# A change to a kernel

A Trainium2 kernel in raw Bass. Each change is traced through the code before it is run; then its result is given, and at the end why.

## The inputs

From the reference program:

~~~python
kernel_name = 'mk_gnn_resnorm_d2_gnn_r32_7a5b5e'
~~~

The reference program's inputs, by name, type and shape:

~~~text
x: float32 [625, 256]
src: int32 [20625]
dst: int32 [20625]
edge_attr_256: float32 [20625, 256]
edge_attr_64: float32 [20625, 64]
L0_gnn_We1: float32 [256, 512]
L0_gnn_be1: float32 [512]
L0_gnn_We2: float32 [512, 256]
L0_gnn_be2: float32 [256]
L0_gnn_Wn1: float32 [256, 512]
L0_gnn_bn1: float32 [512]
L0_gnn_Wn2: float32 [512, 256]
L0_gnn_bn2: float32 [256]
L0_gnn_eps: float32 [1]
L1_gnn_W1: float32 [320, 256]
L1_gnn_b1: float32 [256]
L1_gnn_W2: float32 [256, 256]
L1_gnn_b2: float32 [256]
L1_gnn_Wg: float32 [320, 256]
L1_gnn_bg: float32 [256]
L1_gnn_gamma: float32 [256]
L1_gnn_beta: float32 [256]
~~~

## The kernel

This version passes the check below. Parts that the changes do not touch are left out, as marked.

~~~python
from contextlib import ExitStack
import concourse.bass as bass
from concourse import mybir
F32 = mybir.dt.float32
F32R = mybir.dt.float32r
BF16 = mybir.dt.bfloat16
I32 = mybir.dt.int32
U32 = mybir.dt.uint32
ALU = mybir.AluOpType
ACT = mybir.ActivationFunctionType
AX = mybir.AxisListType
P = 128
NODES = 625
NT = 5
NP = NODES // NT
NHALF = (320, 305)
EDGES = 20625
BLK = 512
TPB = BLK // P
NBLK = -(-EDGES // BLK)
LAST_TILES = -(-(EDGES - (NBLK - 1) * BLK) // (2 * P)) * 2
TILES = (NBLK - 1) * TPB + LAST_TILES
FULL_TILES = EDGES // P
TAIL = EDGES - FULL_TILES * P
D = 256
KD = D // P
HID = 512
KH = HID // P
DE = 64
WIN = 64
NWIN = -(-NODES // WIN)
ACC = NODES + WIN - 1
LN_EPS = 1e-5
WARM_UP = 20
PAD_DST = -100000
LAG = 5
PAIRS = (NBLK - LAG) // 2 - 1
assert LAG + 2 * PAIRS == NBLK - 2 and 2 * DE == P and TPB == 4
def run_steps(eng, step, last, first=0, pairs=PAIRS):
    for b in range(first, LAG):
        step(b, b // 2, b % 2)
    with eng.Fori(0, pairs) as i:
        step(2 * i + LAG, i + LAG // 2, LAG % 2)
        step(2 * i + LAG + 1, i + (LAG + 1) // 2, (LAG + 1) % 2)
    for b in range(LAG + 2 * pairs, last + 1):
        step(b, b // 2, b % 2)
def at_least(b, k):
    return b >= k if isinstance(b, int) else True
def inside(b):
    return 0 <= b < NBLK if isinstance(b, int) else True
def tiles_of(b):
    return LAST_TILES if isinstance(b, int) and b == NBLK - 1 else TPB
def pairs_of(b):
    return tiles_of(b) // 2
def gnn_two_layers(nc, x, xT, src, dst, dst_first, efT, eaT, We1, be1, We2, be2, Wn1, bn1, Wn2, bn2, eps,
                   W1, b1, W2, b2, Wg, bg, gamma, beta, out):
    with ExitStack() as ctx:
        def sb(name, shape, dt=F32):
            return ctx.enter_context(nc.sbuf_tensor(name, shape, dt))
        def sem(name):
            return ctx.enter_context(nc.semaphore(name))
        def two(name):
            return [sem(name + "0"), sem(name + "1")]
        xtab = nc.dram_tensor("xtab", [NODES, D], F32, kind="Internal").ap()
        ptab = nc.dram_tensor("ptab", [NODES, 2 * D], F32, kind="Internal").ap()
# ... lines 66 to 74 left out
        wx = sb("wx", [P, KD, 2 * D])
        wn1 = sb("wn1", [P, KD, HID])
# ... lines 77 to 82 left out
        bn1c = sb("bn1c", [P, KH])
# ... lines 84 to 87 left out
        ones_f = sb("ones_f", [P, P])
        gamma_b = sb("gamma_b", [P, D])
        beta_b = sb("beta_b", [P, D])
        epsp1 = sb("epsp1", [P, 1])
        ident = sb("ident", [P, P])
        xn = sb("xn", [NP, NT, D])
        acc = sb("acc", [P, KD, ACC])
        hT = sb("hT", [P, KD, NODES])
        yn = sb("yn", [NP, NT, D])
        xb2 = yn
        x1 = sb("x1", [NP, NT, D])
        stats = sb("stats", [NP, NT, 6])
        mv = sb("mv", [NP, NT, 2])
        sd = sb("sd", [NP, NT])
        rstd = sb("rstd", [NP, NT])
        src_all = sb("src_all", [P, TILES], I32)
        src_slot = sb("src_slot", [P, 2, TPB], I32)
        turn = sb("turn", [1, 1])
        dst_i = sb("dst_i", [P, TILES], I32)
# ... lines 107 to 125 left out
        r1T = xg[:, :, :, :].rearrange("p a t d -> p (a t d)")[:, 0:KH * NODES].rearrange("p (k n) -> p k n", k=KH)
        pt = mf_gate[0:NP, :, :, :, :].rearrange("p g a t d -> p (g a t d)")[:, 0:NT * 2 * D].rearrange("p (t d) -> p t d", t=NT)
        onehot = sb("onehot", [P, 2, TPB, WIN], BF16)
        bank = [ctx.enter_context(nc.psum_tensor(f"bank{i}", [P, 512], F32)) for i in range(8)]
        s_we1, s_we2, s_w2, s_wp = sem("s_we1"), sem("s_we2"), sem("s_w2"), sem("s_wp")
        s_b2, s_small, s_x, s_idx, s_src, s_nodew = sem("s_b2"), sem("s_small"), sem("s_x"), sem("s_idx"), sem("s_src"), sem("s_nodew")
        s_xtab, s_ptab, s_out = sem("s_xtab"), sem("s_ptab"), sem("s_out")
        pool_const, dve_const = sem("pool_const"), sem("dve_const")
        hi_w, lo_w = sem("hi_w"), sem("lo_w")
        xb2_ready, prep, base_ps, off_ps, flag_ready = sem("xb2_ready"), sem("prep"), sem("base_ps"), sem("off_ps"), sem("flag_ready")
        L = [{n: sem(f"{n}_l{k}") for n in
# ... lines 137 to 140 left out
        gathered = [two("gathered_l0_"), two("gathered_l1_")]
        acc_zero, h0_ready, n1_mm, r1_done, n2_mm, y_done, ln, sq, x1_done = (sem(n) for n in (
            "acc_zero", "h0_ready", "n1_mm", "r1_done", "n2_mm", "y_done", "ln", "sq", "x1_done"))
        lnstep, xbn2_done = sem("lnstep"), sem("xbn2_done")
        b2z = sem("b2z")
        xt_mm, xt_done, p_mm, p_done, fin_mm, fin_done, res_done = (sem(n) for n in (
            "xt_mm", "xt_done", "p_mm", "p_done", "fin_mm", "fin_done", "res_done"))
        block = ctx.enter_context(nc.Block())
        def all_gathered(b, half):
            return 64 * half + 16 * tiles_of(b)
        def rows(w, n):
            return w.rearrange("(k p) n -> p k n", p=P)
        @block.sync
        def _(sp):
            def load0(b, half, q):
                if at_least(b, 2):
                    sp.wait_ge(L[0]["lo_done"], b - 1)
                sp.dma_start(raw[:, q, :, 0:tiles_of(b) * P], efT[:, :, bass.ds(b * BLK, tiles_of(b) * P)]).then_inc(loaded[0][q], 16)
            def load1(b, half, q):
                if at_least(b, 2):
                    sp.wait_ge(L[1]["lo_done"], b - 1)
                else:
                    sp.wait_ge(L[0]["lo_done"], NBLK)
                sp.dma_start(raw[0:DE, q, 0, 0:tiles_of(b) * P], eaT[:, bass.ds(b * BLK, tiles_of(b) * P)]).then_inc(loaded[1][q], 16)
                sp.dma_start(raw[DE:P, q, 0, 0:tiles_of(b) * P], eaT[:, bass.ds(b * BLK, tiles_of(b) * P)]).then_inc(loaded[1][q], 16)
            load0(0, 0, 0)
            sp.dma_start(we1_raw[:, :, :], rows(We1, HID)).then_inc(s_we1, 16)
            sp.dma_start(we2_raw[:, :, :], rows(We2, D)).then_inc(s_we2, 16)
            sp.dma_start(xn[:, :, :], x.rearrange("(t p) d -> p t d", p=NP)).then_inc(s_x, 16)
            sp.dma_start(be2b[:, :], be2.partition_broadcast(P)).then_inc(s_x, 16)
            load0(1, 0, 1)
            sp.wait_ge(xb2_ready, NT)
            sp.dma_start(xtab.rearrange("(t p) d -> p t d", p=NP), xb2[:, :, :]).then_inc(s_xtab, 16)
            load0(2, 1, 0)
            load0(3, 1, 1)
            sp.dma_start(w2_raw[:, :, :], rows(W2, D)).then_inc(s_w2, 16)
            for h in range(2):
                for g, w in enumerate((W1, Wg)):
                    sp.dma_start(wp_raw[h * DE:(h + 1) * DE, g * D:(g + 1) * D], w[D:D + DE, :]).then_inc(s_wp, 16)
            sp.wait_ge(pool_const, 2)
            for row in (0, 32):
                sp.dma_start(b2pad_raw[row:row + 1, :], b2).then_inc(s_b2, 16)
            for g, w in enumerate((W1, Wg)):
                sp.dma_start(wx[:, :, g * D:(g + 1) * D], rows(w[0:D, :], D)).then_inc(s_nodew, 16)
            sp.dma_start(wn1[:, :, :], rows(Wn1, HID)).then_inc(s_nodew, 16)
            sp.dma_start(wn2[:, :, :], rows(Wn2, D)).then_inc(s_nodew, 16)
            sp.dma_start(hT[:, :, :], rows(xT, NODES)).then_inc(s_nodew, 16)
            sp.dma_start(bn2b[:, :], bn2.partition_broadcast(NP)).then_inc(s_nodew, 16)
            sp.dma_start(bpb[:, 0:D], b1.partition_broadcast(NP)).then_inc(s_nodew, 16)
            sp.dma_start(bpb[:, D:2 * D], bg.partition_broadcast(NP)).then_inc(s_nodew, 16)
            sp.dma_start(gamma_b[:, :], gamma.partition_broadcast(P)).then_inc(s_nodew, 16)
            sp.dma_start(beta_b[:, :], beta.partition_broadcast(P)).then_inc(s_nodew, 16)
            run_steps(sp, load0, NBLK - 1, first=4)
            load1(0, 0, 0)
            load1(1, 0, 1)
            sp.wait_ge(p_done, NT)
            sp.dma_start(ptab.rearrange("(t p) d -> p t d", p=NP), pt[:, :, :]).then_inc(s_ptab, 16)
            run_steps(sp, load1, NBLK - 1, first=2)
            sp.wait_ge(res_done, NT)
            sp.dma_start(out.rearrange("(t p) d -> p t d", p=NP), yn[:, :, :]).then_inc(s_out, 16)
            sp.wait_ge(s_out, 16)
        @block.gpsimd
        def _(pool):
            pool.dma_start(first_i[:, :], dst_first).then_inc(s_idx, 16)
            pool.dma_start(dst_i[:, :], dst).then_inc(s_idx, 16)
            pool.dma_start(src_all[:, :], src).then_inc(s_src, 16)
            def slots(k, b, q):
                nc.gpsimd.tensor_copy(src_slot[:, q, 0:tiles_of(b)], src_all[:, bass.ds(b * TPB, tiles_of(b))]).then_inc(L[k]["slot_done"], 1)
            def gather(k, b, half, q, table, width):
                if at_least(b, 2):
                    pool.wait_ge(L[k]["m_done" if k == 0 else "gate_in"], 2 * (b - 1))
                    if k == 1:
                        pool.wait_ge(L[1]["h_mm"], KD * (b - 1))
                pool.wait_ge(L[k]["slot_done"], b + 1)
                nc.gpsimd.tensor_tensor(turn[:, :], iota[0:1, 0:1], iota[0:1, 0:1], ALU.subtract)
                for t in range(tiles_of(b)):
# ... lines 217 to 250 left out
            lo(0, 1, 1, KD)
            pool.wait_ge(s_xtab, 16)
            run_steps(pool, step0, NBLK - 1, pairs=PAIRS - 1)
            def part2_last(b, q):
                pool.wait_ge(L[1]["mp1_done"], 2 * b + pairs_of(b))
                t = tiles_of(b) - 1
                nc.gpsimd.tensor_tensor(mp[2][:, q, t, :], mf[:, q, t, :], mp[1][:, q, t, :],
                                        ALU.subtract).then_inc(L[1]["mp2_pool"], 1)
            def step1(b, half, q):
                if not isinstance(b, int) or b + 1 < NBLK:
# ... lines 261 to 263 left out
                if not isinstance(b, int) or b + 1 < NBLK:
                    lo(1, b + 1, 1 - q, 1)
            pool.wait_ge(gathered[0][0], all_gathered(NBLK - 1, (NBLK - 1) // 2))
            pool.wait_ge(L[0]["slot_done"], NBLK + 1)
            slots(1, 0, 0)
            lo(1, 0, 0, 1)
            pool.wait_ge(L[0]["m_done"], 2 * (NBLK - 1) + pairs_of(NBLK - 1))
            pool.wait_ge(s_ptab, 16)
            gather(1, 0, 0, 0, ptab, 2 * D)
            run_steps(pool, step1, NBLK + 1, pairs=PAIRS - 1)
        @block.scalar
        def _(act):
            def hi(k, b, half, q, n):
                act.wait_ge(loaded[k][q], (16 if k == 0 else 32) * (half + 1))
                if at_least(b, 2):
                    act.wait_ge(L[k]["h_mm" if k == 0 else "u_mm"], (b - 1) * (KH if k == 0 else 2))
                    act.wait_ge(L[k]["lo_done"], b - 1)
                elif k == 1:
                    act.wait_ge(L[0]["h_mm"], NBLK * KH)
                e = tiles_of(b) * P
                nc.scalar.activation(xh[:, q, 0:n, 0:e], raw[:, q, 0:n, 0:e], ACT.Copy).then_inc(L[k]["hi_done"], 1)
            hi(0, 0, 0, 0, KD)
            act.wait_ge(s_we1, 16)
            nc.scalar.activation(we1[0][:, :, :], we1_raw[:, :, :], ACT.Copy).then_inc(hi_w, 1)
            act.dma_start(be1c[:, :], be1).then_inc(s_small, 16)
            act.dma_start(bn1c[:, :], bn1).then_inc(s_small, 16)
            act.dma_start(epsp1[:, :], eps.partition_broadcast(P)).then_inc(s_small, 16)
            act.wait_ge(s_we2, 16)
            nc.scalar.activation(we2[0][:, :, :], we2_raw[:, :, :], ACT.Copy).then_inc(hi_w, 1)
            hi(0, 1, 0, 1, KD)
# ... lines 294 to 313 left out
            def part1(k, b, q, c):
                tiles = slice(2 * c, 2 * c + 2)
                act.wait_ge(L[k]["rest_done"], 2 * b + c + 1)
                nc.scalar.activation(mp[1][:, q, tiles, :], mf[:, q, tiles, :], ACT.Copy).then_inc(L[k]["mp1_done"], 1)
# ... lines 318 to 334 left out
            run_steps(act, step0, NBLK + 1, pairs=PAIRS - 1)
            act.wait_ge(s_w2, 16)
            nc.scalar.activation(w2[0][:, :, :], w2_raw[:, :, :], ACT.Copy).then_inc(hi_w, 1)
            act.wait_ge(s_wp, 64)
            nc.scalar.activation(wp_hi[:, :], wp_raw[:, :], ACT.Copy).then_inc(hi_w, 1)
            act.wait_ge(s_b2, 32)
            nc.scalar.activation(b2hi[:, :], b2pad_raw[:, :], ACT.Copy).then_inc(hi_w, 1)
            hi(1, 0, 0, 0, 1)
            for m in range(KH):
                act.wait_ge(n1_mm, m + 1)
                nc.scalar.activation(r1T[:, m, 0:NHALF[0]], bank[2 * (m % 2)][:, 0:NHALF[0]], ACT.Relu, bias=bn1c[:, m:m + 1]).then_inc(r1_done, 1)
                nc.scalar.activation(r1T[:, m, NHALF[0]:NODES], bank[2 * (m % 2) + 1][:, 0:NHALF[1]], ACT.Relu, bias=bn1c[:, m:m + 1]).then_inc(r1_done, 1)
            def roots(k):
                act.wait_ge(ln, k)
                nc.scalar.activation(sd[:, :], mv[:, :, 1], ACT.Sqrt).then_inc(sq, 1)
            roots(1)
            def gates(b, q):
                act.wait_ge(L[1]["gate_in"], 2 * b + pairs_of(b))
                n = tiles_of(b)
                nc.scalar.activation(gate[:, q, 0:n, :], gate[:, q, 0:n, :], ACT.Sigmoid).then_inc(L[1]["gate_done"], 1)
            def rh(b, q, k):
                act.wait_ge(L[1]["h_mm"], KD * b + k + 1)
                if at_least(b, 2):
                    act.wait_ge(L[1]["z_mm"], 2 * (b - 1))
                e = tiles_of(b) * P
                nc.scalar.activation(hh[:, q, k, 0:e], bank[k][:, 0:e], ACT.Relu).then_inc(L[1]["rh_done"], 1)
            def step1(b, half, q):
                if inside(b):
# ... lines 363 to 374 left out
                        part0(1, b - 1, 1 - q, 1)
                    part1(1, b - 1, 1 - q, 0)
            run_steps(act, step1, NBLK + 1, pairs=PAIRS - 1)
            roots(2)
            roots(3)
        @block.tensor
        def _(pe):
            def scatter(k, b, q, gen):
                S = L[k]
                pe.wait_ge(S["mp2_done"], 2 * b + pairs_of(b))
                if k == 1:
                    pe.wait_ge(S["mp2_pool"], b + 1)
                for w in range(NWIN if gen else 1):
                    n = NWIN * b + w if gen else b
                    u = w % 2 if gen else q
                    pe.wait_ge(S["oh_done"], n + 1)
                    if at_least(b, 2) or w >= 2 or (gen and at_least(b, 1)):
                        pe.wait_ge(S["acc_done"], n - 1)
                    for f in range(KD):
                        for t in range(tiles_of(b)):
                            for part, m in enumerate(mp):
                                mm = nc.tensor.matmul(bank[6 + u][:, f * WIN:(f + 1) * WIN], m[:, q, t, f * P:(f + 1) * P],
                                                      onehot[:, u, t, :], start=(t == 0 and part == 0),
                                                      stop=(t == tiles_of(b) - 1 and part == len(mp) - 1))
                    mm.then_inc(S["summed" if w == (NWIN - 1 if gen else 0) else "window_mm"], 1)
            def h_mm(b, q, chunks=range(KH)):
                pe.wait_ge(L[0]["hi_done"], b + 1)
# ... lines 402 to 411 left out
            def z_mm(b, q):
                pe.wait_ge(L[0]["hl_done"], KH * (b + 1))
                for c in range(pairs_of(b)):
                    if at_least(b, 1):
                        pe.wait_ge(L[0]["m_done"], 2 * (b - 1) + c + 1)
                    for t in (2 * c, 2 * c + 1):
                        passes = [(k, w, v) for k in range(KH) for v, w in ((hh, 0), (hh, 1), (hl, 0))]
                        for n, (k, w, v) in enumerate(passes):
                            mm = nc.tensor.matmul(bank[4 + c][:, (t % 2) * D:(t % 2 + 1) * D], v[:, q, k, t * P:(t + 1) * P],
                                                  we2[w][:, k, :], start=(n == 0), stop=(n == len(passes) - 1))
                    mm.then_inc(L[0]["z_mm"], 1)
            def layer0(gen):
                def step(b, half, q):
                    if inside(b):
                        h_mm(b, q)
                    if inside(b - 1):
                        z_mm(b - 1, 1 - q)
                    if inside(b - 2):
                        scatter(0, b - 2, q, gen)
                run_steps(pe, step, NBLK + 1, first=1)
            pe.wait_ge(prep, 1)
            for _ in range(WARM_UP):
                nc.tensor.matmul(bank[7][:, 0:P], ones_f[:, :], ones_f[:, :], start=True, stop=True)
            pe.wait_ge(prep, 2)
            nc.tensor.matmul(bank[6][:, 0:NBLK], ones1[0:1, :], first_f[0:1, :], start=True, stop=True).then_inc(base_ps, 1)
            pe.wait_ge(hi_w, 1)
            pe.wait_ge(lo_w, 1)
            h_mm(0, 0, chunks=range(2))
            pe.wait_ge(prep, 8)
            nc.tensor.matmul(bank[7][:, 0:1], ones_f[:, :], off[:, :], start=True, stop=True).then_inc(off_ps, 1)
            h_mm(0, 0, chunks=range(2, KH))
            pe.wait_ge(flag_ready, 1)
# ... lines 444 to 447 left out
                layer0(False)
            with pe.Else():
                layer0(True)
            pe.wait_ge(s_nodew, 16 * 10)
            pe.wait_ge(h0_ready, 1)
            starts = (0, NHALF[0])
            for m in range(KH):
                if m >= 2:
                    pe.wait_ge(r1_done, 2 * (m - 1))
                for c in range(2):
                    for k in range(KD):
                        mm = nc.tensor.matmul(bank[2 * (m % 2) + c][:, 0:NHALF[c]], wn1[:, k, m * P:(m + 1) * P],
                                              hT[:, k, starts[c]:starts[c] + NHALF[c]], start=(k == 0), stop=(k == KD - 1))
                mm.then_inc(n1_mm, 1)
            pe.wait_ge(r1_done, 2 * KH)
            for t in range(NT):
                if t >= 2:
                    pe.wait_ge(y_done, t - 1)
                for k in range(KH):
                    mm = nc.tensor.matmul(bank[4 + t % 2][0:NP, 0:D], r1T[:, k, t * NP:(t + 1) * NP], wn2[:, k, :],
                                          start=(k == 0), stop=(k == KH - 1))
                mm.then_inc(n2_mm, 1)
            for t in range(NT):
                pe.wait_ge(x1_done, t + 1)
                if t >= 2:
                    pe.wait_ge(xt_done, t - 1)
                for k in range(KD):
                    mm = nc.tensor.transpose(bank[t % 2][:, k * P:k * P + NP], x1[:, t, k * P:(k + 1) * P], ident[0:NP, 0:NP])
                mm.then_inc(xt_mm, 1)
            for t in range(NT):
                pe.wait_ge(xt_done, t + 1)
                if t >= 2:
                    pe.wait_ge(p_done, t - 1)
                for k in range(KD):
                    mm = nc.tensor.matmul(bank[2 + t % 2][0:NP, :], hT[:, k, t * NP:(t + 1) * NP], wx[:, k, :],
                                          start=(k == 0), stop=(k == KD - 1))
                mm.then_inc(p_mm, 1)
            def th_mm(b, half, q):
                pe.wait_ge(gathered[1][q], all_gathered(b, half))
                e = tiles_of(b) * P
                for k in range(KD):
# ... lines 489 to 496 left out
                    for n, v in enumerate((xh, xl)):
                        mm = nc.tensor.matmul(bank[k][:, 0:e], wp[:, k * P:(k + 1) * P], v[:, q, 0, 0:e],
                                              start=False, stop=(n == 1), skip_group_check=True)
                    mm.then_inc(L[1]["h_mm"], 1)
            def u_mm(b, q):
                for c in range(pairs_of(b)):
# ... lines 503 to 509 left out
            def c_tile(b, q, t):
# ... lines 511 to 519 left out
                if t % 2:
                    mm.then_inc(L[1]["z_mm"], 1)
            def layer1(gen):
                def step(b, half, q):
                    if inside(b):
                        th_mm(b, half, q)
                        u_mm(b, q)
                    if inside(b - 1):
                        for t in range(tiles_of(b - 1)):
                            c_tile(b - 1, 1 - q, t)
                    if inside(b - 2):
                        scatter(1, b - 2, q, gen)
                run_steps(pe, step, NBLK + 1)
            pe.wait_ge(hi_w, 5)
            pe.wait_ge(lo_w, 5)
            with pe.If(outside < 1):
                layer1(False)
            with pe.Else():
                layer1(True)
            pe.wait_ge(L[1]["all_summed"], 1)
            for t in range(NT):
                if t >= 2:
                    pe.wait_ge(fin_done, t - 1)
                for k in range(KD):
                    mm = nc.tensor.transpose(bank[t % 2][0:NP, k * P:(k + 1) * P], acc[:, k, t * NP:(t + 1) * NP], ident[:, :])
                mm.then_inc(fin_mm, 1)
        @block.vector
        def _(dve):
            nprep = [0]
            def p_step(ins):
                nprep[0] += 1
                ins.then_inc(prep, 1)
                dve.wait_ge(prep, nprep[0])
            nc.vector.memset(ones_f[:, :], 1.0)
            p_step(nc.vector.memset(ones1[:, :], 1.0))
            dve.wait_ge(hi_w, 1)
            nc.vector.tensor_tensor(we1[1][:, :, :], we1_raw[:, :, :],
                                    we1[0][:, :, :].bitcast(F32), ALU.subtract).then_inc(lo_w, 1)
            dve.wait_ge(s_idx, 32)
            p_step(nc.vector.tensor_copy(first_f[:, :], first_i[:, :]))
# ... lines 560 to 572 left out
            for t in range(NT):
                nc.vector.tensor_tensor(xb2[:, t, :], xn[:, t, :], be2b[0:NP, :], ALU.add).then_inc(xb2_ready, 1)
            dve.wait_ge(hi_w, 2)
            nc.vector.tensor_tensor(we2[1][:, :, :], we2_raw[:, :, :], we2[0][:, :, :].bitcast(F32), ALU.subtract).then_inc(lo_w, 1)
            def window_multiplied(S, b, gen, w):
                if w == (NWIN - 1 if gen else 0):
                    dve.wait_ge(S["summed"], b + 1)
                else:
                    dve.wait_ge(S["window_mm"], (NWIN - 1) * b + w + 1)
            def one_hot(k, b, q, gen, w=0):
                S = L[k]
# ... lines 584 to 597 left out
            def add_window(k, b, q, gen, w=0):
                S = L[k]
                n = NWIN * b + w if gen else b
                u = w % 2 if gen else q
                window_multiplied(S, b, gen, w)
                if w >= 1 or at_least(b, 1):
                    dve.wait_ge(S["acc_done"], n)
                else:
                    dve.wait_ge(acc_zero, k + 1)
                first = w * WIN if gen else dve.value_load(first_i[0:1, bass.ds(b, 1)], min_val=0, max_val=NODES - 1)
                width = min(WIN, ACC - w * WIN) if gen else WIN
                where = acc[:, :, first:first + width] if gen else acc[:, :, bass.ds(first, WIN)]
                nc.vector.tensor_tensor(
                    where, where, bank[6 + u][:, 0:KD * WIN].rearrange("p (f w) -> p f w", f=KD)[:, :, 0:width],
                    ALU.add).then_inc(S["acc_done"], 1)
            def scatter_all(k, b, q):
                for w in range(NWIN):
                    one_hot(k, b, q, True, w)
                    add_window(k, b, q, True, w)
            def hl_chunk(b, q, m):
                e = tiles_of(b) * P
                dve.wait_ge(L[0]["h_evac"], KH * b + m + 1)
                if at_least(b, 2):
                    dve.wait_ge(L[0]["z_mm"], 2 * (b - 1))
                nc.vector.tensor_tensor(hl[:, q, m, 0:e], hf[:, m % 2, 0:e], hh[:, q, m, 0:e].bitcast(F32), ALU.subtract).then_inc(L[0]["hl_done"], 1)
            def m0(b, half, q, c):
                dve.wait_ge(L[0]["z_mm"], 2 * b + c + 1)
# ... lines 625 to 644 left out
            def layer0(gen):
                def step(b, half, q):
                    second = inside(b - 2) and pairs_of(b - 2) == 2
                    if second:
                        rest(0, b - 2, q, 1)
                    if inside(b - 2) and not gen:
                        one_hot(0, b - 2, q, gen)
                    if inside(b):
                        hl_chunk(b, q, 0)
                    if second:
                        part2(0, b - 2, q, 1)
                    if inside(b):
                        for m in range(1, KH):
                            hl_chunk(b, q, m)
                    if inside(b - 1):
                        hb = half - (q == 0)
                        m0(b - 1, hb, 1 - q, 0)
                        rest(0, b - 1, 1 - q, 0)
                        if pairs_of(b - 1) == 2:
                            m0(b - 1, hb, 1 - q, 1)
                        part2(0, b - 1, 1 - q, 0)
                    if inside(b - 2):
                        if gen:
                            scatter_all(0, b - 2, q)
                        else:
                            add_window(0, b - 2, q, gen)
                run_steps(dve, step, NBLK + 1, first=1)
            dve.wait_ge(off_ps, 1)
            nc.vector.tensor_scalar(off_i[:, :], bank[7][0:1, 0:1], 1.0, None, ALU.min).then_inc(flag_ready, 1)
            for m in range(KH):
                hl_chunk(0, 0, m)
            dve.wait_ge(flag_ready, 1)
            outside = dve.value_load(off_i[0:1, 0:1], min_val=0, max_val=1)
            with dve.If(outside < 1):
                layer0(False)
            with dve.Else():
                layer0(True)
            dve.wait_ge(s_small, 48)
            nc.vector.tensor_scalar(epsp1[:, :], epsp1[:, :], 1.0, None, ALU.add).then_inc(dve_const, 1)
            dve.wait_ge(dve_const, 1)
            dve.wait_ge(s_nodew, 16 * 10)
            nc.vector.scalar_tensor_tensor(out=hT[:, :, :], in0=hT[:, :, :], scalar=epsp1[:, 0:1], in1=acc[:, :, 0:NODES],
                                           op0=ALU.mult, op1=ALU.add).then_inc(h0_ready, 1)
            dve.wait_ge(h0_ready, 1)
            nc.vector.memset(acc[:, :, :], 0.0).then_inc(acc_zero, 1)
            for t in range(NT):
                nc.vector.tensor_tensor(xn[:, t, :], xn[:, t, :], bn2b[:, :], ALU.add).then_inc(xbn2_done, 1)
            dve.wait_ge(hi_w, 5)
            nc.vector.tensor_tensor(w2[1][:, :, :], w2_raw[:, :, :], w2[0][:, :, :].bitcast(F32), ALU.subtract).then_inc(lo_w, 1)
            nc.vector.tensor_copy(wp[0:DE, :], wp_hi[0:DE, :].bitcast(F32))
            nc.vector.tensor_tensor(wp[DE:P, :], wp_raw[DE:P, :], wp_hi[DE:P, :].bitcast(F32), ALU.subtract).then_inc(lo_w, 1)
            nc.vector.tensor_copy(ones_r[:, :], ones_f[:, :])
            nc.vector.memset(b2r[:, :].bitcast(F32), 0.0).then_inc(b2z, 1)
            dve.wait_ge(b2z, 1)
            nc.vector.tensor_copy(b2r[0:32, :], b2hi[0:32, :].bitcast(F32))
            nc.vector.tensor_tensor(b2r[32:64, :], b2pad_raw[32:64, :], b2hi[32:64, :].bitcast(F32), ALU.subtract).then_inc(lo_w, 1)
            nln = [0]
            def link(ins):
                nln[0] += 1
                ins.then_inc(lnstep, 1)
                dve.wait_ge(lnstep, nln[0])
            def moments(k):
                for t in range(NT):
                    ins = nc.vector.bn_stats(stats[:, t, :], yn[:, t, :])
                link(ins)
                for t in range(NT):
                    ins = nc.vector.bn_aggr(mv[:, t, :], stats[:, t, :])
                link(ins)
                nc.vector.tensor_scalar(mv[:, :, 1], mv[:, :, 1], LN_EPS, None, ALU.add).then_inc(ln, 1)
                dve.wait_ge(sq, k)
                link(nc.vector.reciprocal(rstd[:, :], sd[:, :]))
            dve.wait_ge(xbn2_done, NT)
            for t in range(NT):
                dve.wait_ge(n2_mm, t + 1)
                nc.vector.tensor_tensor(yn[:, t, :], bank[4 + t % 2][0:NP, 0:D], xn[:, t, :], ALU.add).then_inc(y_done, 1)
            dve.wait_ge(y_done, NT)
            moments(1)
            for t in range(NT):
                nc.vector.tensor_scalar(x1[:, t, :], yn[:, t, :], mv[:, t, 0:1], rstd[:, t:t + 1], ALU.subtract, ALU.mult).then_inc(x1_done, 1)
            for t in range(NT):
                dve.wait_ge(xt_mm, t + 1)
                nc.vector.tensor_copy(hT[:, :, t * NP:(t + 1) * NP],
                                      bank[t % 2][:, 0:KD * P].rearrange("p (k n) -> p k n", k=KD)[:, :, 0:NP]).then_inc(xt_done, 1)
            for t in range(NT):
                dve.wait_ge(p_mm, t + 1)
                nc.vector.tensor_tensor(pt[:, t, :], bank[2 + t % 2][0:NP, :], bpb[:, :], ALU.add).then_inc(p_done, 1)
            def gate_sum(b, half, q, c):
                dve.wait_ge(L[1]["u_mm"], 2 * b + c + 1)
                if c == 0:
                    dve.wait_ge(gathered[1][q], all_gathered(b, half))
                nc.vector.tensor_tensor(gate[:, q, 2 * c:2 * c + 2, :], bank[2 + c][:, :].rearrange("p (t d) -> p t d", t=2),
                                        xg[:, q, 2 * c:2 * c + 2, D:2 * D], ALU.add).then_inc(L[1]["gate_in"], 1)
            def rl(b, q, k):
                dve.wait_ge(L[1]["rh_done"], KD * b + k + 1)
# ... lines 739 to 741 left out
                nc.vector.scalar_tensor_tensor(out=hl[:, q, k, 0:e], in0=bank[k][:, 0:e], scalar=0.0, in1=hh[:, q, k, 0:e].bitcast(F32),
                                               op0=ALU.max, op1=ALU.subtract).then_inc(L[1]["rl_done"], 1)
            def m1(b, q, c):
                dve.wait_ge(L[1]["z_mm"], 2 * b + c + 1)
# ... lines 746 to 748 left out
                nc.vector.tensor_tensor(mf[:, q, 2 * c:2 * c + 2, :], bank[4 + c][:, :].rearrange("p (t d) -> p t d", t=2),
                                        gate[:, q, 2 * c:2 * c + 2, :], ALU.mult).then_inc(L[1]["m_done"], 1)
            def layer1(gen):
                def step(b, half, q):
                    if inside(b):
                        rl(b, q, 0)
                    if inside(b - 2) and pairs_of(b - 2) == 2:
                        part2(1, b - 2, q, 1)
                    if inside(b):
                        rl(b, q, 1)
                        gate_sum(b, half, q, 0)
                        if pairs_of(b) == 2:
                            gate_sum(b, half, q, 1)
                    if inside(b - 1):
                        m1(b - 1, 1 - q, 0)
                        if pairs_of(b - 1) == 2:
                            m1(b - 1, 1 - q, 1)
                        if not gen:
                            one_hot(1, b - 1, 1 - q, gen)
                        rest(1, b - 1, 1 - q, 0)
                    if inside(b - 3) and not gen:
                        add_window(1, b - 3, 1 - q, gen)
                    if inside(b - 1):
                        if pairs_of(b - 1) == 2:
                            rest(1, b - 1, 1 - q, 1)
                        part2(1, b - 1, 1 - q, 0)
                    if inside(b - 2) and gen:
                        scatter_all(1, b - 2, q)
                run_steps(dve, step, NBLK + 2)
            with dve.If(outside < 1):
                layer1(False)
            with dve.Else():
                layer1(True)
            nc.vector.memset(clamp[:, :], 0.0).then_inc(L[1]["all_summed"], 1)
            for t in range(NT):
                dve.wait_ge(fin_mm, t + 1)
                nc.vector.tensor_tensor(yn[:, t, :], bank[t % 2][0:NP, 0:D], x1[:, t, :], ALU.add).then_inc(fin_done, 1)
            dve.wait_ge(fin_done, NT)
            moments(2)
            for t in range(NT):
                link(nc.vector.tensor_scalar(yn[:, t, :], yn[:, t, :], mv[:, t, 0:1], rstd[:, t:t + 1], ALU.subtract, ALU.mult))
                link(nc.vector.tensor_tensor(yn[:, t, :], yn[:, t, :], gamma_b[0:NP, :], ALU.mult))
                link(nc.vector.tensor_tensor(yn[:, t, :], yn[:, t, :], beta_b[0:NP, :], ALU.add))
                link(nc.vector.tensor_tensor(yn[:, t, :], yn[:, t, :], x1[:, t, :], ALU.add))
            moments(3)
            for t in range(NT):
                nc.vector.tensor_scalar(yn[:, t, :], yn[:, t, :], mv[:, t, 0:1], rstd[:, t:t + 1], ALU.subtract, ALU.mult).then_inc(res_done, 1)
def kernel(**inputs):
    import numpy as np
    import concourse.bacc as bacc
# ... lines 799 to 801 left out
    def edge_tiles(v, fill):
        return np.ascontiguousarray(np.concatenate([v, np.full(pad, fill, v.dtype)]).reshape(TILES, P).T)
    def edges_last(v):
        return np.ascontiguousarray(np.concatenate([v, np.zeros((pad, v.shape[1]), v.dtype)]).T)
# ... lines 806 to 821 left out
    aps = [nc.dram_tensor(k, v.shape, mybir.dt.from_np(v.dtype), kind="ExternalInput").ap() for k, v in arrays.items()]
    aps.append(nc.dram_tensor("out_0", (NODES, D), F32, kind="ExternalOutput").ap())
# ... lines 824 to 827 left out
~~~

## The check

Each version is built for the chip and then run in the instruction-level simulator with its race detector on. The run must end, and the outputs must be finite and agree with the reference within bounds. A version can fail by a data race, a semaphore race, a deadlock, NaN or inf, wrong values, a read of memory that it has not written, or a refusal by the build. The simulator fills memory that was never written with NaN and refuses most reads of bytes that still belong to an earlier tile.

## Change 1, to the kernel above

~~~diff
--- before.py
+++ after.py
@@ -14,6 +14,7 @@
 NT = 5
 NP = NODES // NT
 NHALF = (320, 305)
+FIN_GROUPS = ((0, 3), (3, 5))
 EDGES = 20625
 BLK = 512
 TPB = BLK // P
@@ -31,7 +32,7 @@
 NWIN = -(-NODES // WIN)
 ACC = NODES + WIN - 1
 LN_EPS = 1e-5
-WARM_UP = 20
+WARM_START, WARM_NODE, WARM_EDGE = 20, 12, 40
 PAD_DST = -100000
 LAG = 5
 PAIRS = (NBLK - LAG) // 2 - 1
@@ -100,6 +101,9 @@
         mv = sb("mv", [NP, NT, 2])
         sd = sb("sd", [NP, NT])
         rstd = sb("rstd", [NP, NT])
+        shift = sb("shift", [NP, NT])
+        ln_eps = sb("ln_eps", [NP, 1])
+        table_in = sb("table_in", [1, 1])
         src_all = sb("src_all", [P, TILES], I32)
         src_slot = sb("src_slot", [P, 2, TPB], I32)
         turn = sb("turn", [1, 1])
@@ -141,13 +145,14 @@
         gathered = [two("gathered_l0_"), two("gathered_l1_")]
         acc_zero, h0_ready, n1_mm, r1_done, n2_mm, y_done, ln, sq, x1_done = (sem(n) for n in (
             "acc_zero", "h0_ready", "n1_mm", "r1_done", "n2_mm", "y_done", "ln", "sq", "x1_done"))
-        lnstep, xbn2_done = sem("lnstep"), sem("xbn2_done")
+        lnstep, xbn2_done, x1b_done, shift_done = sem("lnstep"), sem("xbn2_done"), sem("x1b_done"), sem("shift_done")
         b2z = sem("b2z")
-        xt_mm, xt_done, p_mm, p_done, fin_mm, fin_done, res_done = (sem(n) for n in (
-            "xt_mm", "xt_done", "p_mm", "p_done", "fin_mm", "fin_done", "res_done"))
+        xt_mm, xt_done, p_mm, p_done, fin_mm, res_done = (sem(n) for n in (
+            "xt_mm", "xt_done", "p_mm", "p_done", "fin_mm", "res_done"))
         block = ctx.enter_context(nc.Block())
         def all_gathered(b, half):
             return 64 * half + 16 * tiles_of(b)
+        node_starts = (0, NHALF[0])
         def rows(w, n):
             return w.rearrange("(k p) n -> p k n", p=P)
         @block.sync
@@ -193,12 +198,14 @@
             run_steps(sp, load0, NBLK - 1, first=4)
             load1(0, 0, 0)
             load1(1, 0, 1)
-            sp.wait_ge(p_done, NT)
-            sp.dma_start(ptab.rearrange("(t p) d -> p t d", p=NP), pt[:, :, :]).then_inc(s_ptab, 16)
+            for t in range(NT):
+                sp.wait_ge(p_done, t + 1)
+                sp.dma_start(ptab[t * NP:(t + 1) * NP, :], pt[:, t, :]).then_inc(s_ptab, 16)
             run_steps(sp, load1, NBLK - 1, first=2)
-            sp.wait_ge(res_done, NT)
-            sp.dma_start(out.rearrange("(t p) d -> p t d", p=NP), yn[:, :, :]).then_inc(s_out, 16)
-            sp.wait_ge(s_out, 16)
+            for t in range(NT):
+                sp.wait_ge(res_done, t + 1)
+                sp.dma_start(out[t * NP:(t + 1) * NP, :], yn[:, t, :]).then_inc(s_out, 16)
+            sp.wait_ge(s_out, 16 * NT)
         @block.gpsimd
         def _(pool):
             pool.dma_start(first_i[:, :], dst_first).then_inc(s_idx, 16)
@@ -268,7 +275,11 @@
             slots(1, 0, 0)
             lo(1, 0, 0, 1)
             pool.wait_ge(L[0]["m_done"], 2 * (NBLK - 1) + pairs_of(NBLK - 1))
-            pool.wait_ge(s_ptab, 16)
+            pool.wait_ge(x1_done, NT)
+            pool.wait_ge(s_nodew, 16 * 10)
+            nc.gpsimd.tensor_tensor(xn[:, :, :], x1[:, :, :], beta_b[0:NP, :].rearrange("p (o d) -> p o d", o=1).broadcast_to([NP, NT, D]),
+                                    ALU.add).then_inc(x1b_done, 1)
+            pool.wait_ge(s_ptab, 16 * NT)
             gather(1, 0, 0, 0, ptab, 2 * D)
             run_steps(pool, step1, NBLK + 1, pairs=PAIRS - 1)
         @block.scalar
@@ -340,14 +351,25 @@
             act.wait_ge(s_b2, 32)
             nc.scalar.activation(b2hi[:, :], b2pad_raw[:, :], ACT.Copy).then_inc(hi_w, 1)
             hi(1, 0, 0, 0, 1)
-            for m in range(KH):
-                act.wait_ge(n1_mm, m + 1)
-                nc.scalar.activation(r1T[:, m, 0:NHALF[0]], bank[2 * (m % 2)][:, 0:NHALF[0]], ACT.Relu, bias=bn1c[:, m:m + 1]).then_inc(r1_done, 1)
-                nc.scalar.activation(r1T[:, m, NHALF[0]:NODES], bank[2 * (m % 2) + 1][:, 0:NHALF[1]], ACT.Relu, bias=bn1c[:, m:m + 1]).then_inc(r1_done, 1)
-            def roots(k):
-                act.wait_ge(ln, k)
-                nc.scalar.activation(sd[:, :], mv[:, :, 1], ACT.Sqrt).then_inc(sq, 1)
-            roots(1)
+            for c in range(2):
+                cols = slice(node_starts[c], node_starts[c] + NHALF[c])
+                for m in range(KH):
+                    act.wait_ge(n1_mm, KH * c + m + 1)
+                    nc.scalar.activation(r1T[:, m, cols], bank[m][:, 0:NHALF[c]], ACT.Relu, bias=bn1c[:, m:m + 1]).then_inc(r1_done, 1)
+            def root(n, tiles):
+                act.wait_ge(ln, n)
+                nc.scalar.activation(sd[:, tiles], mv[:, tiles, 1], ACT.Sqrt, bias=ln_eps[:, :]).then_inc(sq, 1)
+            def x1_transposed(t):
+                act.wait_ge(xt_mm, t + 1)
+                nc.scalar.activation(acc[:, :, t * NP:(t + 1) * NP],
+                                     bank[t % 2][:, 0:KD * P].rearrange("p (k n) -> p k n", k=KD)[:, :, 0:NP], ACT.Copy).then_inc(xt_done, 1)
+            for t in range(NT):
+                root(t + 1, slice(t, t + 1))
+                if t >= 2:
+                    x1_transposed(t - 2)
+            x1_transposed(NT - 2)
+            x1_transposed(NT - 1)
+            nc.scalar.activation(table_in[:, :], ln_eps[0:1, :], ACT.Sigmoid)
             def gates(b, q):
                 act.wait_ge(L[1]["gate_in"], 2 * b + pairs_of(b))
                 n = tiles_of(b)
@@ -375,8 +397,15 @@
                         part0(1, b - 1, 1 - q, 1)
                     part1(1, b - 1, 1 - q, 0)
             run_steps(act, step1, NBLK + 1, pairs=PAIRS - 1)
-            roots(2)
-            roots(3)
+            nc.scalar.activation(table_in[:, :], ln_eps[0:1, :], ACT.Sqrt)
+            for n in range(2 * len(FIN_GROUPS)):
+                first, end = FIN_GROUPS[n % len(FIN_GROUPS)]
+                root(NT + n + 1, slice(first, end))
+            for g, (first, end) in enumerate(FIN_GROUPS):
+                act.wait_ge(shift_done, g + 1)
+                for t in range(first, end):
+                    nc.scalar.activation(yn[:, t, :], yn[:, t, :], ACT.Identity, bias=shift[:, t:t + 1],
+                                         scale=rstd[:, t:t + 1]).then_inc(res_done, 1)
         @block.tensor
         def _(pe):
             def scatter(k, b, q, gen):
@@ -429,9 +458,11 @@
                     if inside(b - 2):
                         scatter(0, b - 2, q, gen)
                 run_steps(pe, step, NBLK + 1, first=1)
+            def keep_warm(n, spare=bank[7]):
+                for _ in range(n):
+                    nc.tensor.matmul(spare[:, 0:P], ones_f[:, :], ones_f[:, :], start=True, stop=True)
             pe.wait_ge(prep, 1)
-            for _ in range(WARM_UP):
-                nc.tensor.matmul(bank[7][:, 0:P], ones_f[:, :], ones_f[:, :], start=True, stop=True)
+            keep_warm(WARM_START)
             pe.wait_ge(prep, 2)
             nc.tensor.matmul(bank[6][:, 0:NBLK], ones1[0:1, :], first_f[0:1, :], start=True, stop=True).then_inc(base_ps, 1)
             pe.wait_ge(hi_w, 1)
@@ -448,40 +479,56 @@
                 layer0(False)
             with pe.Else():
                 layer0(True)
+            keep_warm(WARM_NODE, bank[0])
             pe.wait_ge(s_nodew, 16 * 10)
-            pe.wait_ge(h0_ready, 1)
-            starts = (0, NHALF[0])
-            for m in range(KH):
-                if m >= 2:
-                    pe.wait_ge(r1_done, 2 * (m - 1))
-                for c in range(2):
+            for c in range(2):
+                cols = slice(node_starts[c], node_starts[c] + NHALF[c])
+                pe.wait_ge(h0_ready, c + 1)
+                for m in range(KH):
+                    if c == 1:
+                        pe.wait_ge(r1_done, m + 1)
                     for k in range(KD):
-                        mm = nc.tensor.matmul(bank[2 * (m % 2) + c][:, 0:NHALF[c]], wn1[:, k, m * P:(m + 1) * P],
-                                              hT[:, k, starts[c]:starts[c] + NHALF[c]], start=(k == 0), stop=(k == KD - 1))
-                mm.then_inc(n1_mm, 1)
-            pe.wait_ge(r1_done, 2 * KH)
-            for t in range(NT):
+                        mm = nc.tensor.matmul(bank[m][:, 0:NHALF[c]], wn1[:, k, m * P:(m + 1) * P], hT[:, k, cols],
+                                              start=(k == 0), stop=(k == KD - 1))
+                    mm.then_inc(n1_mm, 1)
+            def n2(t):
+                pe.wait_ge(r1_done, KH if (t + 1) * NP <= NHALF[0] else 2 * KH)
                 if t >= 2:
                     pe.wait_ge(y_done, t - 1)
                 for k in range(KH):
                     mm = nc.tensor.matmul(bank[4 + t % 2][0:NP, 0:D], r1T[:, k, t * NP:(t + 1) * NP], wn2[:, k, :],
                                           start=(k == 0), stop=(k == KH - 1))
                 mm.then_inc(n2_mm, 1)
-            for t in range(NT):
+            def x1_t(t):
                 pe.wait_ge(x1_done, t + 1)
                 if t >= 2:
                     pe.wait_ge(xt_done, t - 1)
                 for k in range(KD):
                     mm = nc.tensor.transpose(bank[t % 2][:, k * P:k * P + NP], x1[:, t, k * P:(k + 1) * P], ident[0:NP, 0:NP])
                 mm.then_inc(xt_mm, 1)
-            for t in range(NT):
+            def node_products(t):
                 pe.wait_ge(xt_done, t + 1)
                 if t >= 2:
                     pe.wait_ge(p_done, t - 1)
                 for k in range(KD):
-                    mm = nc.tensor.matmul(bank[2 + t % 2][0:NP, :], hT[:, k, t * NP:(t + 1) * NP], wx[:, k, :],
+                    mm = nc.tensor.matmul(bank[2 + t % 2][0:NP, :], acc[:, k, t * NP:(t + 1) * NP], wx[:, k, :],
                                           start=(k == 0), stop=(k == KD - 1))
                 mm.then_inc(p_mm, 1)
+            n2(0)
+            n2(1)
+            n2(2)
+            x1_t(0)
+            n2(3)
+            x1_t(1)
+            node_products(0)
+            n2(4)
+            x1_t(2)
+            node_products(1)
+            x1_t(3)
+            node_products(2)
+            x1_t(4)
+            node_products(3)
+            node_products(4)
             def th_mm(b, half, q):
                 pe.wait_ge(gathered[1][q], all_gathered(b, half))
                 e = tiles_of(b) * P
@@ -532,16 +579,15 @@
                 run_steps(pe, step, NBLK + 1)
             pe.wait_ge(hi_w, 5)
             pe.wait_ge(lo_w, 5)
+            keep_warm(WARM_EDGE)
             with pe.If(outside < 1):
                 layer1(False)
             with pe.Else():
                 layer1(True)
             pe.wait_ge(L[1]["all_summed"], 1)
             for t in range(NT):
-                if t >= 2:
-                    pe.wait_ge(fin_done, t - 1)
                 for k in range(KD):
-                    mm = nc.tensor.transpose(bank[t % 2][0:NP, k * P:(k + 1) * P], acc[:, k, t * NP:(t + 1) * NP], ident[:, :])
+                    mm = nc.tensor.transpose(bank[t][0:NP, k * P:(k + 1) * P], acc[:, k, t * NP:(t + 1) * NP], ident[:, :])
                 mm.then_inc(fin_mm, 1)
         @block.vector
         def _(dve):
@@ -551,6 +597,7 @@
                 ins.then_inc(prep, 1)
                 dve.wait_ge(prep, nprep[0])
             nc.vector.memset(ones_f[:, :], 1.0)
+            nc.vector.memset(ln_eps[:, :], LN_EPS)
             p_step(nc.vector.memset(ones1[:, :], 1.0))
             dve.wait_ge(hi_w, 1)
             nc.vector.tensor_tensor(we1[1][:, :, :], we1_raw[:, :, :],
@@ -602,8 +649,10 @@
                 window_multiplied(S, b, gen, w)
                 if w >= 1 or at_least(b, 1):
                     dve.wait_ge(S["acc_done"], n)
+                elif k == 0:
+                    dve.wait_ge(acc_zero, 1)
                 else:
-                    dve.wait_ge(acc_zero, k + 1)
+                    dve.wait_ge(xt_done, NT)
                 first = w * WIN if gen else dve.value_load(first_i[0:1, bass.ds(b, 1)], min_val=0, max_val=NODES - 1)
                 width = min(WIN, ACC - w * WIN) if gen else WIN
                 where = acc[:, :, first:first + width] if gen else acc[:, :, bass.ds(first, WIN)]
@@ -673,20 +722,20 @@
             nc.vector.tensor_scalar(off_i[:, :], bank[7][0:1, 0:1], 1.0, None, ALU.min).then_inc(flag_ready, 1)
             for m in range(KH):
                 hl_chunk(0, 0, m)
+            dve.wait_ge(s_small, 48)
+            nc.vector.tensor_scalar(epsp1[:, :], epsp1[:, :], 1.0, None, ALU.add).then_inc(dve_const, 1)
             dve.wait_ge(flag_ready, 1)
             outside = dve.value_load(off_i[0:1, 0:1], min_val=0, max_val=1)
             with dve.If(outside < 1):
                 layer0(False)
             with dve.Else():
                 layer0(True)
-            dve.wait_ge(s_small, 48)
-            nc.vector.tensor_scalar(epsp1[:, :], epsp1[:, :], 1.0, None, ALU.add).then_inc(dve_const, 1)
+            dve.wait_ge(s_nodew, 16 * 10)
             dve.wait_ge(dve_const, 1)
-            dve.wait_ge(s_nodew, 16 * 10)
-            nc.vector.scalar_tensor_tensor(out=hT[:, :, :], in0=hT[:, :, :], scalar=epsp1[:, 0:1], in1=acc[:, :, 0:NODES],
-                                           op0=ALU.mult, op1=ALU.add).then_inc(h0_ready, 1)
-            dve.wait_ge(h0_ready, 1)
-            nc.vector.memset(acc[:, :, :], 0.0).then_inc(acc_zero, 1)
+            for c in range(2):
+                cols = slice(node_starts[c], node_starts[c] + NHALF[c])
+                nc.vector.scalar_tensor_tensor(out=hT[:, :, cols], in0=hT[:, :, cols], scalar=epsp1[:, 0:1], in1=acc[:, :, cols],
+                                               op0=ALU.mult, op1=ALU.add).then_inc(h0_ready, 1)
             for t in range(NT):
                 nc.vector.tensor_tensor(xn[:, t, :], xn[:, t, :], bn2b[:, :], ALU.add).then_inc(xbn2_done, 1)
             dve.wait_ge(hi_w, 5)
@@ -703,31 +752,27 @@
                 nln[0] += 1
                 ins.then_inc(lnstep, 1)
                 dve.wait_ge(lnstep, nln[0])
-            def moments(k):
-                for t in range(NT):
-                    ins = nc.vector.bn_stats(stats[:, t, :], yn[:, t, :])
-                link(ins)
-                for t in range(NT):
-                    ins = nc.vector.bn_aggr(mv[:, t, :], stats[:, t, :])
-                link(ins)
-                nc.vector.tensor_scalar(mv[:, :, 1], mv[:, :, 1], LN_EPS, None, ALU.add).then_inc(ln, 1)
-                dve.wait_ge(sq, k)
-                link(nc.vector.reciprocal(rstd[:, :], sd[:, :]))
-            dve.wait_ge(xbn2_done, NT)
-            for t in range(NT):
+            def layernorm1(t):
+                tile = slice(t, t + 1)
                 dve.wait_ge(n2_mm, t + 1)
-                nc.vector.tensor_tensor(yn[:, t, :], bank[4 + t % 2][0:NP, 0:D], xn[:, t, :], ALU.add).then_inc(y_done, 1)
-            dve.wait_ge(y_done, NT)
-            moments(1)
-            for t in range(NT):
-                nc.vector.tensor_scalar(x1[:, t, :], yn[:, t, :], mv[:, t, 0:1], rstd[:, t:t + 1], ALU.subtract, ALU.mult).then_inc(x1_done, 1)
-            for t in range(NT):
-                dve.wait_ge(xt_mm, t + 1)
-                nc.vector.tensor_copy(hT[:, :, t * NP:(t + 1) * NP],
-                                      bank[t % 2][:, 0:KD * P].rearrange("p (k n) -> p k n", k=KD)[:, :, 0:NP]).then_inc(xt_done, 1)
-            for t in range(NT):
+                ins = nc.vector.tensor_tensor(yn[:, t, :], bank[4 + t % 2][0:NP, 0:D], xn[:, t, :], ALU.add)
+                ins.then_inc(y_done, 1)
+                dve.wait_ge(y_done, t + 1)
+                link(nc.vector.bn_stats(stats[:, t, :], yn[:, t, :]))
+                nc.vector.bn_aggr(mv[:, t, :], stats[:, t, :]).then_inc(ln, 1)
+                dve.wait_ge(sq, t + 1)
+                link(nc.vector.reciprocal(rstd[:, tile], sd[:, tile]))
+                nc.vector.tensor_scalar(x1[:, t, :], yn[:, t, :], mv[:, t, 0:1], rstd[:, tile], ALU.subtract, ALU.mult).then_inc(x1_done, 1)
+            def products_out(t):
                 dve.wait_ge(p_mm, t + 1)
                 nc.vector.tensor_tensor(pt[:, t, :], bank[2 + t % 2][0:NP, :], bpb[:, :], ALU.add).then_inc(p_done, 1)
+            dve.wait_ge(xbn2_done, NT)
+            for t in range(NT - 1):
+                layernorm1(t)
+            products_out(0)
+            layernorm1(NT - 1)
+            for t in range(1, NT):
+                products_out(t)
             def gate_sum(b, half, q, c):
                 dve.wait_ge(L[1]["u_mm"], 2 * b + c + 1)
                 if c == 0:
@@ -780,19 +825,37 @@
             with dve.Else():
                 layer1(True)
             nc.vector.memset(clamp[:, :], 0.0).then_inc(L[1]["all_summed"], 1)
-            for t in range(NT):
-                dve.wait_ge(fin_mm, t + 1)
-                nc.vector.tensor_tensor(yn[:, t, :], bank[t % 2][0:NP, 0:D], x1[:, t, :], ALU.add).then_inc(fin_done, 1)
-            dve.wait_ge(fin_done, NT)
-            moments(2)
-            for t in range(NT):
-                link(nc.vector.tensor_scalar(yn[:, t, :], yn[:, t, :], mv[:, t, 0:1], rstd[:, t:t + 1], ALU.subtract, ALU.mult))
-                link(nc.vector.tensor_tensor(yn[:, t, :], yn[:, t, :], gamma_b[0:NP, :], ALU.mult))
-                link(nc.vector.tensor_tensor(yn[:, t, :], yn[:, t, :], beta_b[0:NP, :], ALU.add))
-                link(nc.vector.tensor_tensor(yn[:, t, :], yn[:, t, :], x1[:, t, :], ALU.add))
-            moments(3)
-            for t in range(NT):
-                nc.vector.tensor_scalar(yn[:, t, :], yn[:, t, :], mv[:, t, 0:1], rstd[:, t:t + 1], ALU.subtract, ALU.mult).then_inc(res_done, 1)
+            def moments(tiles, value):
+                for t in tiles:
+                    ins = nc.vector.bn_stats(stats[:, t, :], value(t))
+                link(ins)
+                for t in tiles:
+                    ins = nc.vector.bn_aggr(mv[:, t, :], stats[:, t, :])
+                ins.then_inc(ln, 1)
+            groups = [range(first, end) for first, end in FIN_GROUPS]
+            for tiles in groups:
+                dve.wait_ge(fin_mm, tiles[-1] + 1)
+                moments(tiles, lambda t: bank[t][0:NP, 0:D])
+            dve.wait_ge(x1b_done, 1)
+            for g, tiles in enumerate(groups):
+                dve.wait_ge(sq, NT + g + 1)
+                nc.vector.reciprocal(rstd[:, tiles[0]:tiles[-1] + 1], sd[:, tiles[0]:tiles[-1] + 1])
+                for t in tiles:
+                    ins = nc.vector.scalar_tensor_tensor(out=yn[:, t, :], in0=bank[t][0:NP, 0:D], scalar=mv[:, t, 0:1],
+                                                         in1=gamma_b[0:NP, :], op0=ALU.subtract, op1=ALU.mult)
+                link(ins)
+                for t in tiles:
+                    ins = nc.vector.scalar_tensor_tensor(out=yn[:, t, :], in0=yn[:, t, :], scalar=rstd[:, t:t + 1],
+                                                         in1=xn[:, t, :], op0=ALU.mult, op1=ALU.add)
+                link(ins)
+            for tiles in groups:
+                moments(tiles, lambda t: yn[:, t, :])
+            for g, tiles in enumerate(groups):
+                cols = slice(tiles[0], tiles[-1] + 1)
+                dve.wait_ge(sq, NT + len(groups) + g + 1)
+                link(nc.vector.reciprocal(rstd[:, cols], sd[:, cols]))
+                nc.vector.scalar_tensor_tensor(out=shift[:, cols], in0=mv[:, cols, 0], scalar=-1.0, in1=rstd[:, cols],
+                                               op0=ALU.mult, op1=ALU.mult).then_inc(shift_done, 1)
 def kernel(**inputs):
     import numpy as np
     import concourse.bacc as bacc
~~~

### Trace

1. The diff, in order:
   - Constants: `FIN_GROUPS`, and three warm-up counts.
   - New SBUF: `shift` [125,5], `ln_eps` [125,1], `table_in` [1,1]. New semaphores `x1b_done` and `shift_done`; `fin_done` goes.
   - Sync: `ptab` and `out` stored in five DMAs each, totals 80.
   - Pool: `xn = x1 + beta` before the layer 1 gather.
   - Scalar: r1T by column half, banks 0..3; a root per tile with bias `ln_eps`; transposed x1 copied into `acc`; two table preloads; final roots and final normalisation.
   - Tensor: `keep_warm` on bank 0 and bank 7; node matmuls by half; interleaved n2, x1_t and node_products, the last reading `acc`; final transposes into banks 0..4.
   - Vector: `ln_eps` memset; layer 1's first window waits `xt_done`; the `epsp1` addition moves ahead of layer 0; h0 is done in halves; the memset of `acc` is removed; both layernorm tails are rewritten.

2. Node matmul banks. For c=0 the PE fills banks 0,1,2,3. For c=1 it waits `r1_done, m + 1`, and ACT's m-th increment in half 0 is its read of bank m. For c=1, m=3 the wait is 4, exactly that read. n2(0) and n2(1) need columns up to 250, inside the first 320, so 4 suffices; n2(2) reaches column 375 and waits 8. Counts agree.

3. Can `keep_warm(WARM_NODE, bank[0])` hit an ACT read of bank 0? The last `z_mm` waited `hl_done` = 4*NBLK, and each `hl_chunk` waited `h_evac`. The evacuation lines are left out, but DVE consumes both hf and hh after that count. The printed chain orders the PE behind them. Bank 7 before layer 1 sits behind `h0_ready`, which DVE posts after its layer 0 reads.

4. Deadlock in the interleaving.
   - PE runs n2(0..2), with `y_done` 1 for the last, then x1_t(0), n2(3), x1_t(1), node_products(0).
   - The last needs `xt_done` 1. ACT gives it after root(3), which needs `ln` 3 and so `n2_mm` 3, already issued.
   - DVE does layernorm1(3) on `n2_mm` 4, also issued earlier, then products_out(0) on `p_mm` 1, then layernorm1(4) on `n2_mm` 5.
   - node_products(2) needs `xt_done` 3, after root(5), which needs `ln` 5; n2(4) is already issued.
   - node_products(4) needs `xt_done` 5 and `p_done` 3.
   No cycle.

5. `acc` as x1's transposed home. ACT writes columns 0..624 after `xt_mm`. PE reached x1_t(0) only after `h0_ready` 2, so DVE's reads of layer 0 sums are over. PE reads `acc` after `xt_done`. DVE adds layer 1 windows after `p_mm` 5 and `xt_done` 5. Columns 625..687 are never read afterwards. Dropping `+ x1` at the end matches starting from x1, so the values hold.

6. Pool's `xn` write. `x1_done` 5 follows DVE's last read of `xn`, and `beta_b` is covered by `s_nodew` 160. DVE reads it after `x1b_done` 1. Both operands are in SBUF, so the Pool engine may use them. The first layer 1 gather overwrites r1T's bytes only after `s_ptab` 80, hence after `p_mm` 5 and n2(4).

7. Final tail. `ln` reaches 5, then 6,7 and 8,9; ACT's roots wait 6..9 and `sq` follows; DVE waits 6,7,8,9. Banks 0..4 were last read in layer 1 before `all_summed`. DVE reads of `mv` come behind `sq`, itself behind `ln`. The group reciprocal is followed by a `link` before `rstd` is used. ACT overwrites `yn` after `shift_done`, behind the bn_stats reads. `(bank - mean)*gamma*rstd + x1 + beta` equals the old sequence. `table_in`'s second write is separated from its first by many cross-engine round trips.

8. The moved `epsp1` block. Which waits went with it? Old sequence at the end of layer 0:
   `add_window` → `wait_ge(s_small, 48)` → `tensor_scalar(epsp1...).then_inc(dve_const, 1)` → `wait_ge(dve_const, 1)` → `wait_ge(s_nodew, 16 * 10)` → h0.
   The `dve_const` increment came from a DVE instruction issued after the last `add_window`, so waiting on it held DVE until that instruction, and the in-order one in front of it, had completed. The new order posts `dve_const` before layer 0, so its value is already 1.

9. Is the `acc` read after layer 0 ordered some other way? The last trip is step b = NBLK+1 = 42 (NBLK = 41, so b-2 = 40). It ends with `add_window(0, 40, q, gen)`, whose `tensor_tensor(where, where, bank...)` writes 64 columns of `acc` and posts `acc_done` = 41. After that DVE executes:
   - `wait_ge(s_nodew, 16 * 10)`: posted by load DMAs on the sync queue, queued ahead of the sync engine's remaining layer 0 loads; it says nothing about `acc_done`.
   - `wait_ge(dve_const, 1)`: met since before layer 0.
   - `scalar_tensor_tensor(... in1=acc[:, :, cols] ...)`: reads `acc`.
   No printed line waits `acc_done` 41. The last wait inside `add_window` is `wait_ge(S["acc_done"], n)` with n = 40, the previous window. In the general branch the last window is n = 10*40+9 and its wait is 409, one short of 410, so both branches have the gap.

10. Does queue order on DVE close it? The Trainium skill's VectorE page states that the DRAIN does not make a same-engine read-after-write safe, measured with a stale tail of the previous op's tile, and that a semaphore or an intervening DVE op removes it. Here no DVE compute op intervenes before the c=0 read. Block 40 holds the last edges; if dst is sorted, its window lies near the high node columns and the c=1 half reads it, with one op between. That may soften the effect on silicon, but a semaphore-based ordering check still sees no edge. For that same dependence kind this kernel waits everywhere else: `link`, `acc_done`, `xbn2_done`. Whether `If`/`Else` exit drains the engine is not shown; they are branches of one engine's stream, and nothing printed gives them a completion wait.

11. Other neighbours. The `ln_eps` memset is followed by `p_step` on DVE and read by ACT after `ln` 1, so it is ordered. `hT` halves are disjoint between c=0 and c=1. `epsp1` read-after-write is covered by `dve_const`. DMA totals on `s_ptab` and `s_out` are waited only at 80.

12. Weighing: counts, banks, values and space close. The one open place is the lost `dve_const` barrier between layer 0's last accumulate into `acc` and the h0 read of `acc`. It exists on every schedule and in both branches, and precedes all later stages. The forecast is a data race on `acc`; the remaining doubt is whether leaving the branch orders the engine.

Verdict before the run: it fails with a data race (chance of passing: 14 in 100).

### Result

The version failed with a data race.

~~~text
RaceCondition: Single-core race (core 0)
READ(acc) without proper synchronization with prior op WRITE(acc) which is DVE instruction #509, but this READ is only synchronized with DVE instructions through #508.
Prior Instruction I-9805 : DVE TensorTensor out=[dt.float32@acc_set:R[DVE_tmp_9808][[1376, 128], [688, 2], [1, 64]]] in=[dt.float32@acc_set:R[DVE_tmp_9808][[1376, 128], [688, 2], [1, 64]], dt.float32@bank6_set:[[512, 128], [1, 128]]] op=AluOpType.add  update:S[acc_done_l0]++1
Current Instruction I-10623 : DVE TensorScalarPtr out=[dt.float32@hT_set+320:[[1250, 128], [625, 2], [1, 305]]] in=[dt.float32@hT_set+320:[[1250, 128], [625, 2], [1, 305]], dt.float32@epsp1_set:[[1, 128], [1, 1]], dt.float32@acc_set+320:[[1376, 128], [688, 2], [1, 305]]] op0=AluOpType.mult reverse0=False op1=AluOpType.add reverse1=False apply_transpose=False is_tensor_scalar_addr=False is_scalar_tensor_tensor=True is_tensor_tensor_scan=False negate_second_output=False  update:S[h0_ready]++1
~~~

## Trying a fix

Steps 8 and 9 found this fault: write I-9805, DVE #509, is block 40's window add; read I-10623 is h0's c=1 half. A repair must wait for `acc_done_l0` at 41, or 410 in the general branch, so it belongs inside `layer0(gen)`, where `gen` is known.

~~~diff
--- before.py
+++ after.py
@@ -719,4 +719,5 @@
                             add_window(0, b - 2, q, gen)
                 run_steps(dve, step, NBLK + 1, first=1)
+                dve.wait_ge(L[0]["acc_done"], NWIN * NBLK if gen else NBLK)
             dve.wait_ge(off_ps, 1)
             nc.vector.tensor_scalar(off_i[:, :], bank[7][0:1, 0:1], 1.0, None, ALU.min).then_inc(flag_ready, 1)
~~~

Each window add posts `acc_done` once, so 41 or 410 is reached exactly when the last add has completed, and both h0 halves come behind it. The add's own inputs do not depend on this wait, so no deadlock arises. The remaining risk is a second fault that the first hid, in the left-out bank 0 evacuation or the rewritten layernorm tails; the printed counts there close. Chance of passing: 86 in 100.

The patched version passed the check.

The run confirms that waiting for the last window's own `acc_done` removes the race on the branch it took, the windowed one; the count 410 of the general branch was not run, and the patched version was not run on a chip. The patch cures the fault. It keeps the whole change and adds one wait. The "must" before the patch is too strong: moving the `epsp1` block back behind layer 0 would also serve, since its increment follows the last add on the same engine, but it undoes that hunk.

## Why change 1 failed

The deciding rule is the Trainium skill's, from its VectorE page: queue order on that engine does not make a same-engine read-after-write safe. Before the change, the `wait_ge(dve_const, 1)` behind layer 0 protected these lines.

The skill also measured that one intervening DVE op removes the stale read. The first half's update stands between the named pair, so this pair likely comes out right on a chip. A last window reaching below column 320 would lose that protection.

The trace in hindsight. Steps 8 to 10 decided it; step 10 also placed the overlap in the c=1 half, as the message does.

Step 5 is false in "Columns 625..687 are never read afterwards": `add_window` in layer 1 reads and rewrites its whole window, and the general branch's w=9 covers 576..639. Those columns merely reach no output.

The result settles the doubt whether leaving the branch orders the engine: it does not for this checker. Step 3 leaned on left-out evacuation lines; the patched version keeps that code.

To carry over. When an instruction and its increment move ahead of a phase, check what else its later wait was ordering. For each VectorE read, after the phase, of bytes that VectorE wrote in it, find a wait or an explicit drain that covers the last write to those bytes: for example a wait on that write's own increment, or on the increment of a later VectorE compute instruction, as `dve_const` was before the change.
